# A change to a kernel

A Trainium2 kernel in Tile for eight cores. Each change is traced through the code before it is run; then its result is given, and at the end why.

## The inputs

From the reference program:

~~~python
kernel_name = 'mk_hybrid_d1_jaxref_r8_314518'
~~~

The reference program's inputs, by name, type and shape, before any split over the cores:

~~~text
L0_attn_a_x: bfloat16 [1, 2048, 128]
L0_attn_a_W_K: bfloat16 [16, 64, 128]
L0_attn_a_W_Q: bfloat16 [16, 64, 128]
L0_attn_a_W_V: bfloat16 [16, 64, 128]
L0_attn_a_W_O: bfloat16 [128, 1024]
L0_attn_b_w_qkv: bfloat16 [384, 128]
L0_attn_b_b_qkv: bfloat16 [384]
L0_attn_b_w_out: bfloat16 [128, 128]
L0_attn_b_b_out: bfloat16 [128]
L0_ffn_w_red: bfloat16 [128, 16]
L0_ffn_wg: bfloat16 [8, 16]
L0_ffn_w1: bfloat16 [8, 128, 512]
L0_ffn_b1: bfloat16 [8, 512]
L0_ffn_w2: bfloat16 [8, 512, 128]
L0_ffn_b2: bfloat16 [8, 128]
~~~

## The kernel

This version passes the check below.

~~~python
from contextlib import ExitStack
import concourse.bass as bass
from concourse import mybir
from concourse.kernels.custom_comms.mesh import (
    tile_mesh_allgather_device,
    tile_mesh_alltoall_device,
)
F32 = mybir.dt.float32
BF = mybir.dt.bfloat16
U32 = mybir.dt.uint32
AF = mybir.ActivationFunctionType
ALU = mybir.AluOpType
AX = mybir.AxisListType
CORES = ("core_a", "core_b", "hbm")
GROUPS = [list(range(8))]
def input_shard_spec():
    return {
        "L0_attn_a_W_K": (CORES, None, None),
        "L0_attn_a_W_Q": (CORES, None, None),
        "L0_attn_a_W_V": (CORES, None, None),
    }
def kernel(tc, ins, outs):
    with ExitStack() as ctx:
        _build(ctx, tc, ins, outs)
H = mybir.dt.float16
I32 = mybir.dt.int32
ET = mybir.EngineType
PLAN = """
n a:h a:gelu n n a:y13 c:pa2 a:sel0 c:pa3 a:sel1 c:pow a:pow c:xn a:xn c:tr a:tr c:xb a:xb c:lg a:qkv a:E c:gate b
a:pst c:h2 a:st c:y0 a:S0 c:y1 a a:S1 c:y2 a a:S2 c:y3 a a:S3 c:pow a c:xn a:prefix c:tr a c:xb a:pc2
c:qkv a:cx c:E a:pct c:pst a:cxT c:st a:pob c:S0 a:pow a:xn c c:S2 a:tr c a c:prefix a:gate
"""
S4_SAFE = (75.0 / 16.0) ** 4
def _build(ctx, tc, ins, outs):
    nc = tc.nc
    out = outs[0]
    x = ins["L0_attn_a_x"]
    sb = ctx.enter_context(tc.tile_pool(name="sb", bufs=1))
    wk = ctx.enter_context(tc.tile_pool(name="wk", bufs=3))
    psS = ctx.enter_context(tc.tile_pool(name="psS", bufs=2, space=bass.MemoryType.PSUM))
    psZ = ctx.enter_context(tc.tile_pool(name="psZ", bufs=2, space=bass.MemoryType.PSUM))
    psM = ctx.enter_context(tc.tile_pool(name="psM", bufs=1, space=bass.MemoryType.PSUM))
    psD = ctx.enter_context(tc.tile_pool(name="psD", bufs=1, space=bass.MemoryType.PSUM))
    def s_tile(nm, dt=F32):
        return psS.tile([128, 2, 512 if dt == F32 else 1024], dt, tag="s", name=nm)
    def z_tile(nm):
        return [psZ.tile([128, 512], F32, tag="z", name=f"{nm}_{h}") for h in range(2)]
    def m_tile(nm, dt=F32):
        return psM.tile([128, 512 if dt == F32 else 1024], dt, tag="m", name=nm)
    def d_tile(nm, dt=F32):
        return psD.tile([128, 512 if dt == F32 else 1024], dt, tag="d", name=nm)
    mm = nc.tensor.matmul
    tr = nc.tensor.transpose
    V = nc.vector
    stt = nc.vector.scalar_tensor_tensor
    nc.scalar.preload_act_table_set("natural_log_exp_and_others")
    xs = sb.tile([128, 16, 128], BF, name="xs")
    xv = x[0, :, :].rearrange("(j b p) d -> j p b d", j=4, p=128)
    wqkv_a = sb.tile([128, 3, 128], BF, name="wqkv_a")
    load = nc.sync.dma_start
    load(out=xs[:, 0:4, :], in_=xv[0])
    for i, nm in enumerate(("L0_attn_a_W_Q", "L0_attn_a_W_K", "L0_attn_a_W_V")):
        load(out=wqkv_a[:, i, :], in_=ins[nm].rearrange("h e d -> (h e) d"))
    for j in range(1, 4):
        load(out=xs[:, 4 * j : 4 * j + 4, :], in_=xv[j])
    wo = sb.tile([128, 8, 128], BF, name="wo")
    load(out=wo[:], in_=ins["L0_attn_a_W_O"].rearrange("m (c f) -> m c f", c=8))
    wred = sb.tile([128, 16], BF, name="wred")
    load(out=wred[:], in_=ins["L0_ffn_w_red"][:, :])
    wg = sb.tile([8, 16], BF, name="wg")
    load(out=wg[:], in_=ins["L0_ffn_wg"][:, :])
    w1r = sb.tile([128, 8, 512], BF, name="w1r")
    w1b = sb.tile([128, 8, 512], BF, name="w1b")
    w2 = sb.tile([128, 8, 4, 128], BF, name="w2")
    w1d, w2d = ins["L0_ffn_w1"], ins["L0_ffn_w2"]
    load(out=w1r[0:1, :, :], in_=ins["L0_ffn_b1"][:, :].unsqueeze(0))
    for hf in range(2):
        es = slice(4 * hf, 4 * hf + 4)
        load(out=w1r[1:128, es, :], in_=w1d[es, 1:128, :].rearrange("e d f -> d e f"))
        load(out=w1b[1:128, es, :], in_=w1d[es, 0, :].partition_broadcast(127))
    pid_sp = nc.sync.partition_id()
    xo = sb.tile([128, 2, 128], BF, name="xo")
    for j in range(4):
        load(out=xo[64 * (j % 2) : 64 * (j % 2) + 64, j // 2, :],
             in_=x[0, bass.ds(pid_sp * 64 + 512 * j, 64), :])
    for e in range(8):
        load(out=w2[:, e], in_=w2d[e].rearrange("(k p) d -> p k d", p=128))
    b2r = sb.tile([128, 1024], BF, name="b2r")
    wl = sb.tile([128, 3, 128], BF, name="wl")
    load(out=wl[:], in_=ins["L0_attn_b_w_qkv"].rearrange("(c o) d -> o c d", c=3))
    bl = sb.tile([128, 3], BF, name="bl")
    load(out=bl[:], in_=ins["L0_attn_b_b_qkv"].rearrange("(c o) -> o c", c=3))
    wob = sb.tile([128, 128], BF, name="wob")
    load(out=wob[:], in_=ins["L0_attn_b_w_out"][:, :])
    bob = sb.tile([128, 128], BF, name="bob")
    load(out=bob[:], in_=ins["L0_attn_b_b_out"][:].partition_broadcast(128))
    wz = sb.tile([128, 512], BF, name="wz")
    V.memset(wz[:], 0.0)
    idf = sb.tile([128, 128], F32, name="idf")
    V.memset(idf[:], 0.0)
    nc.gpsimd.affine_select(out=idf[:], in_=idf[:], compare_op=ALU.not_equal, fill=1.0, base=0,
                            pattern=[[-1, 128]], channel_multiplier=1)
    idb = sb.tile([128, 128], BF, name="idb")
    idh = sb.tile([128, 128], H, name="idh")
    epsc = sb.tile([128, 1], F32, name="epsc")
    V.memset(epsc[:], 1e-5)
    mhalf = sb.tile([128, 8], F32, name="mhalf")
    V.memset(mhalf[:], -0.5)
    neg1 = sb.tile([128, 1], F32, name="neg1")
    V.memset(neg1[:], -1.0)
    e8 = sb.tile([128, 8], F32, name="e8")
    V.memset(e8[:], 2.718281828459045)
    V.memset(b2r[:], 0.0)
    zsm = sb.tile([128, 32], BF, name="zsm")
    V.memset(zsm[:], 0.0)
    load(out=w1b[0:1, :, :], in_=zsm[:])
    onesf = sb.tile([128, 128], F32, name="onesf")
    V.memset(onesf[:], 1.0)
    caus = sb.tile([128, 2, 128], BF, name="caus")
    V.memset(caus[:], 1.0)
    nc.gpsimd.affine_select(out=caus[:], in_=caus[:], compare_op=ALU.is_ge, fill=0.0, base=0,
                            pattern=[[0, 2], [1, 128]], channel_multiplier=-1)
    VV = sb.tile([128, 16, 2, 65], H, name="VV")
    nc.gpsimd.memset(VV[:, :, :, 64:65], 1.0)
    wT = sb.tile([128, 3, 128], BF, name="wT")
    xT = sb.tile([128, 2048], H, name="xT")
    QT = sb.tile([128, 2048], H, name="QT")
    KT = sb.tile([128, 2048], H, name="KT")
    def prep_stats(js):
        n = 4 * len(js)
        nm = "".join(map(str, js))
        st = wk.tile([128, n, 6], F32, tag=f"st{n}", name=f"st{nm}_{len(recv)}")
        s = wk.tile([128, 4, n], F32, tag=f"lns{n}", name=f"lns{nm}_{len(recv)}")
        r = wk.tile([128, 2, n], F32, tag=f"lnr{n}", name=f"lnr{nm}_{len(recv)}")
        d, v = s[:, 0, :], s[:, 1, :]
        def bn(k):
            V.bn_stats(out=st[:, k, :], in_=xs[:, 4 * js[0] + k, :])
        def small(fast):
            V.tensor_sub(d, st[:, :, 1], st[:, :, 4])
            V.tensor_add(v, st[:, :, 2], st[:, :, 5])
            V.tensor_add(s[:, 3, :], st[:, :, 1], st[:, :, 4])
            stt(out=d, in0=d, scalar=32.0, in1=d, op0=ALU.mult, op1=ALU.mult)
            V.tensor_add(v, v, d)
            if fast:
                nc.scalar.activation(s[:, 2, :], v, AF.Ln, scale=1.0 / 128, bias=epsc[:])
                nc.scalar.activation(r[:, 0, :], s[:, 2, :], AF.Exp, scale=-0.5)
            else:
                V.tensor_scalar(out=s[:, 2, :], in0=v, scalar1=1.0 / 128, scalar2=1e-5, op0=ALU.mult, op1=ALU.add)
                nc.gpsimd.tensor_tensor(out=r[:, 0, :], in0=s[:, 2, :], in1=mhalf[:, 0:n], op=ALU.pow)
        def nmr():
            stt(out=r[:, 1, :], in0=s[:, 3, :], scalar=-0.5, in1=r[:, 0, :], op0=ALU.mult, op1=ALU.mult)
        return r, bn, small, nmr
    def prep_apply(j, r, k0, engs):
        xn = wk.tile([128, 4, 128], H, tag="xn", name=f"xn{j}_{len(recv)}")
        for b in range(4):
            if engs[b] is nc.scalar:
                nc.scalar.activation(xn[:, b, :], xs[:, 4 * j + b, :], AF.Identity, scale=r[:, 0, k0 + b : k0 + b + 1],
                                     bias=r[:, 1, k0 + b : k0 + b + 1])
            else:
                engs[b].tensor_scalar(out=xn[:, b, :], in0=xs[:, 4 * j + b, :], scalar1=r[:, 0, k0 + b : k0 + b + 1],
                                      scalar2=r[:, 1, k0 + b : k0 + b + 1], op0=ALU.mult, op1=ALU.add)
        return xn
    def prep_xT(j, xn, mk):
        pt = mk(f"pt{j}_{len(recv)}", H)
        for b in range(4):
            tr(pt[:, 128 * b : 128 * b + 128], xn[:, b, :], idh[:])
        yield
        V.tensor_copy(xT[:, 512 * j : 512 * j + 512], pt[:, 0:512])
    def prep_qk(j, i, dst, mk, copies):
        cs = slice(512 * j, 512 * j + 512)
        pq = mk(f"pqk{j}_{i}_{len(recv)}")
        mm(pq[:], wT[:, i, :], xT[:, cs], start=True, stop=True)
        yield
        for eng, lo, hi in copies:
            (eng.copy if eng is nc.scalar else eng.tensor_copy)(dst[:, 512 * j + lo : 512 * j + hi], pq[:, lo:hi])
    def prep_v(j, mk):
        pv = mk(f"pv{j}_{len(recv)}")
        for b in range(4):
            mm(pv[:, 128 * b : 128 * b + 128], xT[:, 512 * j + 128 * b : 512 * j + 128 * b + 128], wT[:, 2, :],
               start=True, stop=True, skip_group_check=True)
        yield
        V.tensor_copy(VV[:, 4 * j : 4 * j + 4, :, 0:64], pv[:].rearrange("p (b h e) -> p b h e", b=4, h=2))
    def run(gen):
        try:
            while True:
                next(gen)
        except StopIteration as e:
            return e.value
    def s1_tile(nm, dt=F32):
        return s_tile(nm, dt)[:, 0, :]
    def prep(j, mk):
        r, bn, small, nmr = prep_stats((j,))
        for k in range(4):
            bn(k)
        small(True)
        nmr()
        run(prep_xT(j, prep_apply(j, r, 0, [V] * 4), mk))
        run(prep_qk(j, 0, QT, mk, [(V, 0, 512)]))
        run(prep_qk(j, 1, KT, mk, [(V, 0, 512)]))
        run(prep_v(j, mk))
    recv = []
    send = [sb.tile([128, 512], H, name=f"send{j}") for j in range(4)]
    def slow_attention(send2):
        for j in range(4):
            prep(j, m_tile)
        pcm = m_tile("pcm", BF)
        tr(pcm[:, 0:128], caus[:, 0, :], idb[:])
        cneg = sb.tile([128, 128], F32, name="cneg")
        V.tensor_scalar(out=cneg[:], in0=pcm[:, 0:128], scalar1=-1.0, scalar2=1e30, op0=ALU.add, op1=ALU.mult)
        for j in range(4):
            zn = wk.tile([128, 4, 2, 64], H, tag="zn", bufs=2, name=f"szn{j}")
            for q4 in range(4):
                qb = 4 * j + q4
                for h in range(2):
                    hr_ = slice(64 * h, 64 * h + 64)
                    S = wk.tile([128, 2048], F32, tag="sS", bufs=1, name=f"sS{qb}_{h}")
                    for kc in range(0, qb + 1, 4):
                        w = 128 * min(4, qb + 1 - kc)
                        ps = m_tile(f"sps{qb}_{h}_{kc}")
                        mm(ps[:, 0:w], QT[hr_, 128 * qb : 128 * qb + 128], KT[hr_, 128 * kc : 128 * kc + w],
                           start=True, stop=True)
                        V.tensor_copy(S[:, 128 * kc : 128 * kc + w], ps[:, 0:w])
                    n = 128 * (qb + 1)
                    V.tensor_add(S[:, n - 128 : n], S[:, n - 128 : n], cneg[:])
                    mxs = wk.tile([128, 3], F32, tag="mxs", name=f"smx{qb}_{h}")
                    V.tensor_reduce(out=mxs[:, 0:1], in_=S[:, 0:n], axis=AX.X, op=ALU.max)
                    V.tensor_scalar(out=mxs[:, 1:2], in0=mxs[:, 0:1], scalar1=-0.125, scalar2=None, op0=ALU.mult)
                    P = wk.tile([128, 2048], BF, tag="sP", bufs=1, name=f"sP{qb}_{h}")
                    nc.scalar.activation(P[:, 0:n], S[:, 0:n], AF.Exp, scale=0.125, bias=mxs[:, 1:2],
                                         accum_out=mxs[:, 2:3])
                    zz = d_tile(f"szz{qb}_{h}")
                    for kb in range(qb + 1):
                        pp = m_tile(f"spp{qb}_{h}_{kb}", BF)
                        tr(pp[:, 0:128], P[:, 128 * kb : 128 * kb + 128], idb[:])
                        PT = wk.tile([128, 128], BF, tag="sPT", bufs=2, name=f"sPT{qb}_{h}_{kb}")
                        V.tensor_copy(PT[:], pp[:, 0:128])
                        mm(zz[:, 0:64], PT[:], VV[:, kb, h, 0:64], start=(kb == 0), stop=(kb == qb))
                    V.reciprocal(mxs[:, 0:1], mxs[:, 2:3])
                    V.tensor_scalar(out=zn[:, q4, h, :], in0=zz[:, 0:64], scalar1=mxs[:, 0:1], scalar2=None,
                                    op0=ALU.mult)
            pz = m_tile(f"spz{j}", H)
            for q4 in range(4):
                tr(pz[:, 128 * q4 : 128 * q4 + 128], zn[:, q4].rearrange("p h e -> p (h e)"), idh[:])
            V.tensor_copy(send2[j][:], pz[:, 0:512])
    def exchange(j, src, stream):
        rv = sb.tile([128, 8, 64], H, name="recv" + stream)
        tile_mesh_alltoall_device(tc, rv[:], src[:].rearrange("p (s t) -> p s t", s=8),
                                  replica_groups=GROUPS, stream=stream)
        recv.append(rv)
    ZW = 80
    off = (0, ZW - 65)
    vflat = VV[:].rearrange("p k h e -> p k (h e)")
    units = [(j, kb) for j in range(4) for kb in range(4 * j + 4)]
    Ss, Ps, zs, norms = {}, {}, {}, []
    def score(i):
        j, kb = units[i]
        c0 = max(0, kb - 4 * j)
        w = 512 - 128 * c0
        S = Ss[i] = s_tile(f"S{i}")
        for h in range(2):
            mm(S[:, h, 0:w], KT[64 * h : 64 * h + 64, 128 * kb : 128 * kb + 128],
               QT[64 * h : 64 * h + 64, 512 * j + 128 * c0 : 512 * j + 512], start=True, stop=True)
    def soft(i):
        j, kb = units[i]
        c0 = max(0, kb - 4 * j)
        w = 512 - 128 * c0
        P = Ps[i] = wk.tile([128, 2, 512], BF, tag="P", bufs=5, name=f"P{i}")
        nc.scalar.activation(P[:, :, 0:w], Ss.pop(i)[:, :, 0:w], AF.Exp, scale=0.125)
        if kb >= 4 * j:
            V.tensor_mul(P[:, :, 0:128], P[:, :, 0:128], caus[:])
    def values(i):
        j, kb = units[i]
        c0 = max(0, kb - 4 * j)
        if kb == 0:
            zs[j] = z_tile(f"z{j}")
        z, P = zs[j], Ps.pop(i)
        for h in range(2):
            for qb in range(c0, 4):
                mm(z[h][:, ZW * qb : ZW * qb + ZW], P[:, h, 128 * (qb - c0) : 128 * (qb - c0) + 128],
                   vflat[:, kb, (130 - ZW) * h : (130 - ZW) * h + ZW], start=(kb == 0 and qb == 0), stop=(kb == 4 * j + qb), skip_group_check=True)
        if kb == 4 * j + 3:
            norms.append(normalise(j))
    def normalise(j):
        zv = [zs[j][h][:, 0 : 4 * ZW].rearrange("p (q e) -> p q e", q=4) for h in range(2)]
        rl = wk.tile([128, 2, 4], F32, tag="rl", name=f"rl{j}")
        zn = wk.tile([128, 4, 2, 64], H, tag="zn", bufs=2, name=f"zn{j}")
        for h in range(2):
            V.reciprocal(rl[:, h, :], zv[h][:, :, off[h] + 64])
            V.tensor_mul(zn[:, :, h, :], zv[h][:, :, off[h] : off[h] + 64],
                         rl[:, h, :].unsqueeze(2).to_broadcast([128, 4, 64]))
        yield
        pz = m_tile(f"pz{j}", H)
        for qb in range(4):
            tr(pz[:, 128 * qb : 128 * qb + 128], zn[:, qb].rearrange("p h e -> p (h e)"), idh[:])
        yield
        V.tensor_copy(send[j][:], pz[:, 0:512])
        exchange(j, send[j], f"a{j}")
    def step(gens):
        while gens:
            try:
                return next(gens[0])
            except StopIteration:
                gens.pop(0)
        return 1
    badi = sb.tile([128, 1], I32, name="badi")
    def flag_g():
        Mh = sb.tile([128, 2, 128], BF, name="Mh")
        for h in range(2):
            pm = m_tile(f"pm{h}")
            mm(pm[:, 0:128], wqkv_a[64 * h : 64 * h + 64, 0, :], wqkv_a[64 * h : 64 * h + 64, 1, :], start=True,
               stop=True)
            yield
            V.tensor_copy(Mh[:, h, :], pm[:, 0:128])
            yield 1
        pm2 = m_tile("pm2")
        for h in range(2):
            mm(pm2[:, 128 * h : 128 * h + 128], Mh[:, h, :], Mh[:, h, :], start=True, stop=True,
               skip_group_check=True)
        yield
        sqc = sb.tile([128, 256], F32, name="sqc")
        sqj = sb.tile([128, 2, 128], F32, name="sqj")
        sq4 = sb.tile([128, 2], F32, name="sq4")
        V.tensor_copy(sqc[:], pm2[:, 0:256])
        V.tensor_mul(sqj[:].rearrange("p a b -> p (a b)"), sqc[:], sqc[:])
        V.tensor_reduce(out=sq4[:], in_=sqj[:], axis=AX.X, op=ALU.add)
        yield 1
        pm3 = m_tile("pm3")
        mm(pm3[:, 0:2], onesf[:], sq4[:], start=True, stop=True)
        yield
        badf = sb.tile([128, 2], F32, name="badf")
        badm = sb.tile([128, 1], F32, name="badm")
        V.tensor_scalar(out=badf[:], in0=pm3[:, 0:2], scalar1=S4_SAFE, scalar2=0.0, op0=ALU.is_lt, op1=ALU.is_equal)
        V.tensor_reduce(out=badm[:], in_=badf[:], axis=AX.X, op=ALU.max)
        badg = sb.tile([128, 8, 1], F32, name="badg")
        tile_mesh_allgather_device(tc, badg[:], badm[:], "R p f -> S p R f", replica_groups=GROUPS, stream="bad")
        yield 1
        flags.append(badg)
    flags = []
    c64 = sb.tile([128, 64], H, name="c64")
    nc.gpsimd.memset(c64[:], 1.0)
    for g in range(2):
        nc.gpsimd.affine_select(out=c64[64 * g : 64 * g + 64, :], in_=c64[64 * g : 64 * g + 64, :],
                                compare_op=ALU.is_ge, fill=0.0, base=0,
                                pattern=[[1, 64]], channel_multiplier=-1)
    hm = sb.tile([128, 16], F32, name="hm")
    nc.gpsimd.memset(hm[:], 1.0)
    nc.gpsimd.affine_select(out=hm[:], in_=hm[:], compare_op=ALU.is_ge, fill=0.0, base=0,
                            pattern=[[-8, 16]], channel_multiplier=1)
    nc.gpsimd.affine_select(out=hm[:], in_=hm[:], compare_op=ALU.is_ge, fill=0.0, base=7,
                            pattern=[[8, 16]], channel_multiplier=-1)
    hr = sb.tile([128, 4], F32, name="hr")
    V.tensor_reduce(out=hr[:], in_=hm[:].rearrange("p (g i) -> p i g", i=4), axis=AX.X, op=ALU.add)
    row0 = sb.tile([128, 128], BF, name="row0")
    nc.gpsimd.memset(row0[:], 0.0)
    nc.gpsimd.memset(row0[0:1, :], 1.0)
    iota8 = sb.tile([128, 8], F32, name="iota8")
    nc.gpsimd.iota(iota8[:], pattern=[[1, 8]], base=0, channel_multiplier=0, allow_small_or_imprecise_dtypes=True)
    W1 = sb.tile([128, 8, 512], H, name="W1")
    def w1_g():
        for e in range(8):
            nc.gpsimd.tensor_tensor(out=W1[:, e, :], in0=w1r[:, e, :], in1=w1b[:, e, :], op=ALU.subtract)
            yield
    load(out=b2r[0:1, :], in_=ins["L0_ffn_b2"].rearrange("e d -> (e d)").unsqueeze(0))
    xnt = {}
    for nm in ("m1b0", "lb0", "m2b0", "m1b1", "lb1", "m2b1"):
        xnt[nm] = sb.tile([128, 128], F32, name="xn_" + nm)
        nc.gpsimd.memset(xnt[nm][:, 0:1], 1.0)
    va2 = []
    for b in range(2):
        va = sb.tile([128, 2, 16, 9], H, name=f"va{b}")
        nc.gpsimd.memset(va[:], 0.0)
        for g in range(2):
            nc.gpsimd.memset(va[64 * g : 64 * g + 64, g, :, 8:9], 1.0)
        va2.append(va)
    before = sb.tile([128, 8, 8], F32, name="before")
    nc.gpsimd.memset(before[:], 1.0)
    nc.gpsimd.affine_select(out=before[:], in_=before[:], compare_op=ALU.is_gt, fill=0.0, base=0,
                            pattern=[[1, 8], [-1, 8]], channel_multiplier=0)
    Wm = sb.tile([128, 2, 9, 2], F32, name="Wm")
    pid_pool = nc.gpsimd.partition_id()
    nc.gpsimd.memset(Wm[:], 0.0)
    nc.gpsimd.memset(Wm[:, 1, 0:8, 0:1], 1.0)
    nc.gpsimd.memset(Wm[:, :, 8:9, 0:1], 1.0)
    for g in range(2):
        nc.gpsimd.tensor_copy(Wm[:, g, 0:8, g], before[:, bass.ds(pid_pool, 1), :].rearrange("p o c -> p (o c)"))
    sta = [sb.tile([128, 9, 18], F32, name=f"sta{b}") for b in range(2)]
    for b in range(2):
        nc.gpsimd.memset(sta[b][:, 8, :], 0.0)
    woT = sb.tile([128, 8, 128], BF, name="woT")
    G = sb.tile([128, 8], F32, name="G")
    wlT = sb.tile([128, 4, 128], H, name="wlT")
    def out_w():
        for hf in range(2):
            po = m_tile(f"po{hf}", BF)
            for c in range(4):
                tr(po[:, 128 * c : 128 * c + 128], wo[:, 4 * hf + c, :], idb[:])
            yield
            V.tensor_copy(woT[:, 4 * hf : 4 * hf + 4, :].rearrange("p a b -> p (a b)"), po[:, 0:512])
            yield 1
    def gate_w():
        wgf = sb.tile([8, 16], F32, name="wgf")
        sq = sb.tile([8, 16], F32, name="sq")
        nw = sb.tile([8, 2], F32, name="nw")
        V.tensor_copy(wgf[:], wg[:])
        V.tensor_mul(sq[:], wgf[:], wgf[:])
        V.tensor_reduce(out=nw[:, 0:1], in_=sq[:], axis=AX.X, op=ALU.add)
        V.tensor_scalar_max(nw[:, 0:1], nw[:, 0:1], 1e-8)
        nc.gpsimd.tensor_tensor(out=nw[:, 1:2], in0=nw[:, 0:1], in1=mhalf[0:8, 0:1], op=ALU.pow)
        yield 1
        pg = m_tile("pg", BF)
        tr(pg[0:16, 0:128], wred[:], idb[:])
        yield
        wredT = sb.tile([16, 128], F32, name="wredT")
        V.tensor_copy(wredT[:], pg[0:16, 0:128])
        yield 1
        wredC = sb.tile([16, 128], F32, name="wredC")
        V.tensor_scalar(out=wredC[:], in0=wredT[:], scalar1=wredT[:, 0:1], scalar2=None, op0=ALU.subtract)
        V.tensor_scalar(out=wgf[:], in0=wgf[:], scalar1=nw[:, 1:2], scalar2=None, op0=ALU.mult)
        yield 1
        pg2 = m_tile("pg2")
        tr(pg2[0:16, 0:8], wgf[:], idf[0:8, 0:8])
        yield
        wgT = sb.tile([16, 8], F32, name="wgT")
        V.tensor_copy(wgT[:], pg2[0:16, 0:8])
        yield 1
        pg3 = m_tile("pg3")
        mm(pg3[:, 0:8], wredC[:], wgT[:], start=True, stop=True)
        yield
        V.tensor_copy(G[:], pg3[:, 0:8])
        yield 1
    def lin_w(mk):
        wl2 = sb.tile([128, 3, 128], H, name="wl2")
        wlc = sb.tile([128, 3], F32, name="wlc")
        V.tensor_copy(wlc[:], wl[:, :, 0])
        for c in range(3):
            V.tensor_scalar(out=wl2[:, c, :], in0=wl[:, c, :], scalar1=wlc[:, c : c + 1], scalar2=None,
                            op0=ALU.subtract)
        V.tensor_scalar_add(wl2[:, 0:2, 0], bl[:, 0:2], 1.0)
        V.tensor_copy(wl2[:, 2:3, 0], bl[:, 2:3])
        wobh = sb.tile([128, 128], H, name="wobh")
        V.tensor_copy(wobh[:], wob[:])
        yield
        pl = mk("pl", H)
        for c in range(3):
            tr(pl[:, 128 * c : 128 * c + 128], wl2[:, c, :], idh[:])
        tr(pl[:, 384:512], wobh[:], idh[:])
        yield
        V.tensor_copy(wlT[:].rearrange("p a b -> p (a b)"), pl[:, 0:512])
        yield
    pfx = ""
    def out_proj(b, mk):
        pa = mk(pfx + f"pa{b}")
        for j in (2 * b, 2 * b + 1):
            p0 = 64 * (j % 2)
            for c in range(8):
                mm(pa[p0 : p0 + 64, 0:128], recv[j][:, c, :], woT[:, c, :], start=(c == 0), stop=(c == 7),
                   skip_group_check=True)
            yield "pa%d" % j
        x1 = sb.tile([128, 128], F32, name=pfx + f"x1_{b}")
        V.tensor_add(x1[:], pa[:, 0:128], xo[:, b, :])
        return x1[:]
    def norm(src, nm, mk):
        xn = xnt[nm[-4:] if nm[-4:] in xnt else nm[-3:]]
        st = wk.tile([128, 6], F32, tag="st1", name=pfx + nm + "st")
        ag = wk.tile([128, 4], F32, tag="ag1", name=pfx + nm + "ag")
        V.bn_stats(out=st[:], in_=src)
        V.bn_aggr(out=ag[:, 0:2], in_=st[:])
        V.tensor_scalar_add(ag[:, 2:3], ag[:, 1:2], 1e-5)
        nc.gpsimd.tensor_tensor(out=ag[:, 3:4], in0=ag[:, 2:3], in1=mhalf[:, 0:1], op=ALU.pow)
        yield "pow"
        V.tensor_scalar(out=xn[:, 1:128], in0=src[:, 1:128], scalar1=ag[:, 0:1], scalar2=ag[:, 3:4],
                        op0=ALU.subtract, op1=ALU.mult)
        yield "xn"
        t = mk(nm + "xT")
        tr(t[:, 0:128], xn[:], idf[:])
        yield "tr"
        xb = wk.tile([128, 128], H, tag="xb" + nm[-2:], name=pfx + nm + "xb")
        V.tensor_copy(xb[:], t[:, 0:128])
        return t, xb
    def gate(t, nm, copy):
        xf = wk.tile([128, 128], F32, tag="xf", name=pfx + nm + "xf")
        copy(xf[:], t[:, 0:128])
        yield
        lg = t[:, 128:136]
        mm(lg, xf[:], G[:], start=True, stop=True, skip_group_check=True)
        mx = wk.tile([128, 8], F32, tag="mx", name=pfx + nm + "mx")
        ix = wk.tile([128, 8], U32, tag="ix", name=pfx + nm + "ix")
        u = wk.tile([128, 8], F32, tag="u", name=pfx + nm + "u")
        eu = wk.tile([128, 8], F32, tag="eu", name=pfx + nm + "eu")
        sm = wk.tile([128, 3], F32, tag="sm", name=pfx + nm + "sm")
        g = wk.tile([128, 8], F32, tag="g", name=pfx + nm + "g")
        oh = wk.tile([128, 8], H, tag="oh", name=pfx + nm + "oh")
        yield
        V.max(out=mx[:], in_=lg)
        V.tensor_scalar(out=u[:], in0=lg, scalar1=mx[:, 0:1], scalar2=None, op0=ALU.subtract)
        nc.gpsimd.tensor_tensor(out=eu[:], in0=e8[:], in1=u[:], op=ALU.pow)
        V.max_index(out=ix[:], in_max=mx[:], in_values=lg)
        V.tensor_copy(sm[:, 0:1], ix[:, 0:1])
        V.tensor_scalar(out=oh[:], in0=iota8[:], scalar1=sm[:, 0:1], scalar2=None, op0=ALU.is_equal)
        def weights():
            V.tensor_reduce(out=sm[:, 1:2], in_=eu[:], axis=AX.X, op=ALU.add)
            V.reciprocal(sm[:, 2:3], sm[:, 1:2])
            V.tensor_scalar(out=g[:], in0=oh[:], scalar1=sm[:, 2:3], scalar2=None, op0=ALU.mult)
            return g
        return oh, weights
    def moe_masked(src, nm, mk, dst, mk2=None):
        t, xb = yield from norm(src, nm, mk)
        oh, weights = yield from gate(t, nm, V.tensor_copy)
        yield "gate"
        xm = sb.tile([128, 8, 128], H, name=pfx + nm + "xm")
        for hf in range(2):
            bc = mk(f"{nm}bc{hf}")
            for i in range(4):
                e = 4 * hf + i
                mm(bc[:, 128 * i : 128 * i + 128], oh[:, e : e + 1].to_broadcast([128, 128]), idh[:],
                   start=True, stop=True, skip_group_check=True)
            yield
            V.tensor_mul(xm[:, 4 * hf : 4 * hf + 4, :], bc[:].rearrange("p (e t) -> p e t", e=4),
                         xb[:].unsqueeze(1).to_broadcast([128, 4, 128]))
            yield
        g = weights()
        hp = mk(nm + "h")
        for f in range(4):
            for e in range(8):
                mm(hp[:, 128 * f : 128 * f + 128], W1[:, e, 128 * f : 128 * f + 128], xm[:, e, :],
                   start=(f == 0 and e == 0), stop=(e == 7), skip_group_check=True)
            yield "h" if f == 3 else None
        hs = wk.tile([128, 512], H, tag="hm", bufs=1, name=pfx + nm + "hs")
        nc.scalar.activation(hs[:], hp[:], AF.Gelu)
        yield "gelu"
        halves = [sb.tile([128, 128], F32, name=f"{pfx}{nm}half{i}") for i in range(2)]
        accs = [src, None]
        both = mk2(nm + "y") if mk2 else None
        ys = []
        def experts(eg):
            y = both[:, eg, :] if both is not None else mk(f"{nm}y{eg}")[:]
            ys.append(y)
            mm(y, row0[:], b2r[:, 512 * eg : 512 * eg + 512], start=True, stop=False, skip_group_check=True)
            for f in range(4):
                mm(y.rearrange("p (e d) -> p e d", e=4), hs[:, 128 * f : 128 * f + 128],
                   w2[:, 4 * eg : 4 * eg + 4, f, :], start=False, stop=(f == 3), skip_group_check=True)
                if f % 2:
                    yield "y%d%d" % (eg, f)
        def select(eg):
            for i in range(4):
                e = 4 * eg + i
                yi, ge, k = ys[eg][:, 128 * i : 128 * i + 128], g[:, e : e + 1], i % 2
                if accs[k] is None:
                    V.tensor_scalar(out=halves[k][:], in0=yi, scalar1=ge, scalar2=None, op0=ALU.mult)
                else:
                    stt(out=halves[k][:], in0=yi, scalar=ge, in1=accs[k], op0=ALU.mult, op1=ALU.add)
                accs[k] = halves[k][:]
            return "sel%d" % eg
        yield from experts(0)
        if both is not None:
            yield from experts(1)
        yield select(0)
        if both is None:
            yield from experts(1)
        yield select(1)
        if dst is None:
            dst = sb.tile([128, 128], F32, name=f"{pfx}{nm}o")[:]
        V.tensor_add(dst, accs[0], accs[1])
        return dst
    def moe_dense(src, nm, mk, dst):
        t, xb = yield from norm(src, nm, mk)
        zt = z_tile(nm + "y")
        hps = []
        def hidden(pr):
            hp = s_tile(f"{nm}h{pr}")
            for i in range(2):
                for f in range(4):
                    mm(hp[:, i, 128 * f : 128 * f + 128], W1[:, 2 * pr + i, 128 * f : 128 * f + 128], xb[:],
                       start=True, stop=True, skip_group_check=True)
            hps.append(hp)
        gt = gate(t, nm, nc.scalar.copy)
        next(gt)
        yield "xb"
        hidden(0)
        next(gt)
        yield "lg"
        hidden(1)
        for pr in range(4):
            mm(zt[pr % 2][:, 256 * (pr // 2) : 256 * (pr // 2) + 256], row0[:], b2r[:, 256 * pr : 256 * pr + 256],
               start=(pr < 2), stop=False, skip_group_check=True)
        oh, weights = run(gt)
        yield "gate"
        hss = []
        def act(pr):
            hs = wk.tile([128, 2, 512], H, tag="hd", bufs=4, name=f"{nm}hs{pr}")
            nc.scalar.activation(hs[:], hps[pr][:], AF.Gelu)
            hss.append(hs)
        act(0)
        act(1)
        hidden(2)
        yield "h2"
        act(2)
        g = weights()
        acc = src
        def y(e):
            c = 256 * (e // 4) + 128 * (e % 2)
            return zt[e // 2 % 2][:, c : c + 128]
        def select(pr, acc):
            for e in (2 * pr, 2 * pr + 1):
                if e == 7 and dst is not None:
                    na = dst
                else:
                    na = wk.tile([128, 128], F32, tag="acc" + nm[-2:], name=f"{pfx}{nm}acc{e}")[:]
                stt(out=na, in0=y(e), scalar=g[:, e : e + 1], in1=acc, op0=ALU.mult, op1=ALU.add)
                acc = na
            return acc
        for pr in range(4):
            for e in (2 * pr, 2 * pr + 1):
                for f in range(4):
                    mm(y(e), hss[pr][:, e % 2, 128 * f : 128 * f + 128], w2[:, e, f, :], start=False, stop=(f == 3),
                       skip_group_check=True)
            if pr == 0:
                hidden(3)
                act(3)
            yield "y%d" % pr
            if pr:
                acc = select(pr - 1, acc)
        return select(3, acc)
    def lin_attn(b, x2, mk, mk2, scores):
        nm = f"{pfx}lb{b}"
        t0, xb = yield from norm(x2, nm, mk)
        x2b = sb.tile([128, 128], F32, name=pfx + f"x2b{b}")
        nc.gpsimd.tensor_tensor(out=x2b[:], in0=x2, in1=bob[:], op=ALU.add)
        yield "xb"
        t = mk2(nm + "qkv")
        mm(t[:, 256:512], xb[:], wlT[:, 1:3, :].rearrange("p a b -> p (a b)"), start=True, stop=True,
           skip_group_check=True)
        for c in range(2):
            mm(t[:, 128 * c : 128 * c + 128], wlT[:, c, :], xb[:], start=True, stop=True, skip_group_check=True)
        E = sb.tile([128, 384], F32, name=pfx + nm + "E")
        kt = sb.tile([128, 128], H, name=pfx + nm + "kt")
        qkT = sb.tile([128, 2, 128], H, name=pfx + nm + "qkT")
        va = va2[b]
        yield "qkv"
        nc.scalar.activation(E[:, 256:384], t[:, 256:384], AF.Exp, bias=neg1[:])
        nc.scalar.activation(E[:, 0:256], t[:, 0:256], AF.Exp, bias=neg1[:])
        for g in range(2):
            V.tensor_copy(va[64 * g : 64 * g + 64, g, :, 0:8],
                          t[64 * g : 64 * g + 64, 384:512].rearrange("p (h e) -> p h e", h=16))
        stt(out=kt[:], in0=E[:, 256:384], scalar=1.0, in1=t[:, 256:384], op0=ALU.min, op1=ALU.max)
        stt(out=qkT[:].rearrange("p a b -> p (a b)"), in0=E[:, 0:256], scalar=1.0, in1=t[:, 0:256],
            op0=ALU.min, op1=ALU.max)
        yield "E"
        pst = mk(nm + "pst")
        mm(pst[:, 0:288], kt[:], va[:].rearrange("p g h e -> p (g h e)"), start=True, stop=True)
        yield "pst"
        Qx = sb.tile([128, 4, 128], H, name=pfx + nm + "Qx")
        stm = sb.tile([128, 2, 16, 9], F32, name=pfx + nm + "stm")
        st = sb.tile([128, 2, 9], F32, name=pfx + nm + "st_")
        V.tensor_mul(stm[:], pst[:, 0:288].rearrange("p (g h e) -> p g h e", g=2, h=16),
                     hm[:].unsqueeze(1).unsqueeze(3).to_broadcast([128, 2, 16, 9]))
        V.tensor_reduce(out=st[:], in_=stm[:].rearrange("p g h e -> p g e h"), axis=AX.X, op=ALU.add)
        tile_mesh_allgather_device(tc, sta[b][:, 0:8, :], st[:].rearrange("p g e -> p (g e)"), "R p f -> S p R f",
                                   replica_groups=GROUPS, stream=pfx + f"st{b}")
        for i in range(4):
            V.tensor_scalar(out=Qx[:, i, :], in0=qkT[:, 0, :], scalar1=hr[:, i : i + 1], scalar2=None, op0=ALU.mult)
        yield "st"
        A = sb.tile([128, 16, 64], BF, name=pfx + nm + "A")
        for rgs, view in scores(nm):
            if rgs[0]:
                yield
            for k, rg in enumerate(rgs):
                gs = slice(32 * rg, 32 * rg + 32)
                for par in range(2):
                    ts = slice(64 * par, 64 * par + 64)
                    mm(view[64 * par : 64 * par + 64, k, 0:256], qkT[gs, 1, ts], Qx[gs, :, ts],
                       start=True, stop=True, skip_group_check=True, tile_position=(32 * rg, 64 * par))
            n = len(rgs)
            yield "S%d" % rgs[0]
            V.tensor_mul(A[:, 4 * rgs[0] : 4 * rgs[0] + 4 * n, :].rearrange("p (k i) t -> p k i t", k=n),
                         view[:, :, 0:256].rearrange("p k (i t) -> p k i t", t=64),
                         c64[:].unsqueeze(1).unsqueeze(1).to_broadcast([128, n, 4, 64]))
        yield
        pc = mk(nm + "pc")
        for par in range(2):
            for h in range(16):
                mm(pc[64 * par : 64 * par + 64, 9 * h : 9 * h + 9], A[:, h, :], va[:, par, h, :],
                   start=(h == 0), stop=False, skip_group_check=True)
        yield "prefix"
        if b:
            carry()
        sw = sb.tile([128, 2, 18, 9], F32, name=pfx + nm + "sw")
        V.tensor_mul(sw[:], sta[b][:].rearrange("p c (g e) -> p (c g) e", g=2).unsqueeze(1)
                     .to_broadcast([128, 2, 18, 9]),
                     Wm[:].rearrange("p a c g -> p a (c g)").unsqueeze(3).to_broadcast([128, 2, 18, 9]))
        pre = sb.tile([128, 2, 9], F32, name=pfx + nm + "pre")
        V.tensor_reduce(out=pre[:], in_=sw[:].rearrange("p a c e -> p a e c"), axis=AX.X, op=ALU.add)
        Sx = sb.tile([128, 2, 16, 9], BF, name=pfx + nm + "Sx")
        V.tensor_mul(Sx[:], pre[:].unsqueeze(2).to_broadcast([128, 2, 16, 9]),
                     hm[:].unsqueeze(1).unsqueeze(3).to_broadcast([128, 2, 16, 9]))
        yield
        for par in range(2):
            mm(pc[64 * par : 64 * par + 64, 0:144], qkT[:, 0, 64 * par : 64 * par + 64],
               Sx[:, par].rearrange("p h e -> p (h e)"), start=False, stop=True, skip_group_check=True)
        yield "pc2"
        den = sb.tile([128, 16], F32, name=pfx + nm + "den")
        rden = sb.tile([128, 16], F32, name=pfx + nm + "rden")
        cx = sb.tile([128, 128], H, name=pfx + nm + "cx")
        pcv = pc[:, 0:144].rearrange("p (h e) -> p h e", e=9)
        V.tensor_scalar_add(den[:], pcv[:, :, 8], 1e-6)
        V.reciprocal(rden[:], den[:])
        V.tensor_mul(cx[:].rearrange("p (h e) -> p h e", h=16), pcv[:, :, 0:8],
                     rden[:].unsqueeze(2).to_broadcast([128, 16, 8]))
        yield "cx"
        pct = mk(nm + "pct", H)
        tr(pct[:, 0:128], cx[:], idh[:])
        yield "pct"
        cxT = sb.tile([128, 128], H, name=pfx + nm + "cxT")
        V.tensor_copy(cxT[:], pct[:, 0:128])
        yield "cxT"
        pob = mk(nm + "pob")
        mm(pob[:, 0:128], cxT[:], wlT[:, 3, :], start=True, stop=True)
        yield "pob"
        x3 = sb.tile([128, 128], F32, name=pfx + nm + "x3")
        V.tensor_add(x3[:], pob[:, 0:128], x2b[:])
        return x3[:]
    def scores_d(nm):
        for rg in range(4):
            t = d_tile(f"{nm}pS{rg}")
            yield (rg,), t[:].unsqueeze(1)
    def scores_s(nm):
        for pr in range(2):
            t = s_tile(f"{nm}pS{pr}")
            yield (2 * pr, 2 * pr + 1), t
    def finish(b, x4):
        fin = sb.tile([128, 8, 128], BF, name=pfx + f"fin{b}")
        tile_mesh_allgather_device(tc, fin[:], x4, "R p f -> S p R f", replica_groups=GROUPS, stream=pfx + f"fin{b}")
        ov = out[0, 1024 * b : 1024 * b + 1024, :].rearrange("(g c t) d -> g t c d", g=2, c=8)
        for g in range(2):
            (nc.scalar if b and g else nc.sync).dma_start(out=ov[g], in_=fin[64 * g : 64 * g + 64])
    def carry():
        V.tensor_reduce(out=sta[1][:, 8, 0:9], in_=sta[0][:].rearrange("p c (g e) -> p e c g", g=2), axis=AX.XY,
                        op=ALU.add)
    x4 = [sb.tile([128, 128], BF, name=f"x4_{b}") for b in range(2)]
    def chain_a():
        yield
        nmr23()
        xn2 = prep_apply(2, r23, 0, [V, V, nc.gpsimd, nc.gpsimd])
        xn3 = prep_apply(3, r23, 4, [nc.gpsimd] * 4)
        yield
        yield
        for j, xn in ((2, xn2), (3, xn3)):
            gens = [prep_xT(j, xn, d_tile), prep_qk(j, 0, QT, d_tile, [(V, 0, 512)]),
                    prep_qk(j, 1, KT, d_tile, [(V, 0, 512)]), prep_v(j, d_tile)]
            for gen in gens[0 : 4 if j == 2 else 3]:
                yield from gen
                yield
        x1 = yield from out_proj(0, d_tile)
        x2 = yield from moe_masked(x1, "m1b0", d_tile, None, s_tile)
        x3 = yield from lin_attn(0, x2, d_tile, d_tile, scores_d)
        x4_ = yield from moe_masked(x3, "m2b0", d_tile, x4[0][:])
        finish(0, x4_)
    def chain_b():
        yield from prep_qk(1, 1, KT, m_tile, [(V, 0, 512)])
        yield 1
        yield from prep_v(1, m_tile)
        yield 1
        for gen in (out_w(), gate_w()):
            yield from gen
        yield from prep_v(3, m_tile)
        yield 1
        for gen in (lin_w(m_tile), flag_g()):
            yield from gen
    def chain_c():
        y1 = yield from out_proj(1, m_tile)
        y2 = yield from moe_dense(y1, "m1b1", m_tile, None)
        y3 = yield from lin_attn(1, y2, m_tile, s1_tile, scores_s)
        y4 = yield from moe_dense(y3, "m2b1", m_tile, x4[1][:])
        finish(1, y4)
    def warm(n):
        t = z_tile(f"warm{len(warms)}")[0]
        warms.append(n)
        for _ in range(n):
            mm(t[:], wz[:, 0:128], wz[:], start=True, stop=True, skip_group_check=True)
    warms = []
    with tc.manual_schedule(engines={ET.PE, ET.Activation, ET.DVE, ET.Pool}):
        warm(8)
        tr_w = m_tile("pw", BF)
        r0, bn0, small0, nmr0 = prep_stats((0,))
        r1, bn1, small1, nmr1 = prep_stats((1,))
        r23, bn23, small23, nmr23 = prep_stats((2, 3))
        for k in range(4):
            bn0(k)
        small0(True)
        V.tensor_copy(idh[:], idf[:])
        V.tensor_copy(idb[:], idf[:])
        for k in range(2):
            bn1(k)
        nmr0()
        for i in range(3):
            tr(tr_w[:, 128 * i : 128 * i + 128], wqkv_a[:, i, :], idb[:])
        xn0 = prep_apply(0, r0, 0, [V, nc.scalar, V, nc.scalar])
        warm(2)
        V.tensor_copy(wT[:].rearrange("p a b -> p (a b)"), tr_w[:, 0:384])
        for k in range(2, 4):
            bn1(k)
        run(prep_xT(0, xn0, d_tile))
        warm(2)
        small1(True)
        run(prep_qk(0, 0, QT, s1_tile, [(nc.scalar, 0, 512)]))
        run(prep_qk(0, 1, KT, s1_tile, [(V, 0, 128), (V, 128, 512)]))
        nmr1()
        warm(2)
        score(0)
        xn1 = prep_apply(1, r1, 0, [V] * 4)
        run(prep_v(0, m_tile))
        warm(1)
        score(1)
        soft(0)
        run(prep_xT(1, xn1, d_tile))
        soft(1)
        warm(1)
        score(2)
        warm(1)
        run(prep_qk(1, 0, QT, m_tile, [(V, 0, 512)]))
        for k in range(4):
            bn23(k)
        soft(2)
        score(3)
        values(0)
        for k in range(4, 8):
            bn23(k)
        soft(3)
        score(4)
        small23(False)
        values(1)
        ca, cb, cw = [chain_a()], [chain_b()], [w1_g()]
        N = len(units)
        todo = [2, 3]
        at = {"a": None, "c": None}
        clean = 1
        for i in range(4, N):
            soft(i)
            todo.append(i)
            if i + 1 < N:
                score(i + 1)
            while len(todo) > 2:
                v = todo.pop(0)
                values(v)
                if units[v][1] == 4 * units[v][0] + 3:
                    step(norms)
                    break
            if norms:
                if clean and i >= 8:
                    step(norms)
                else:
                    clean = step(cb)
            else:
                clean = step(cb)
            if at["a"] != "h":
                at["a"] = step(ca)
            if i >= 5:
                step(cw)
        for v in todo:
            values(v)
        while cb:
            step(cb)
        cc = [chain_c()]
        order = {"a": ca, "c": cc, "n": norms}
        for word in PLAN.split():
            if word[0] == "w":
                warm(int(word[1:]))
            elif word[0] == "b":
                V.tensor_reduce(out=badi[0:1, :], in_=flags[0][0:1].rearrange("p a b -> p (a b)"), axis=AX.X,
                                op=ALU.max)
            elif word[1:]:
                while at[word[0]] != word[2:]:
                    at[word[0]] = step(order[word[0]])
                    assert order[word[0]], word
            else:
                at[word[0]] = step(order[word[0]])
        assert not norms
        while ca or cc:
            step(cc)
            step(ca)
    bad = nc.values_load(badi[0:1, 0:1], engines=[ET.PE, ET.Activation, ET.DVE, ET.Pool, ET.SP], min_val=0, max_val=1)
    with tc.If(bad > 0):
        send2 = [sb.tile([128, 512], H, name=f"slow_send{j}") for j in range(4)]
        slow_attention(send2)
        recv.clear()
        pfx = "slow_"
        for j in range(4):
            exchange(j, send2[j], f"slow_a{j}")
        x3 = run(lin_attn(0, run(moe_masked(run(out_proj(0, d_tile)), "m1b0", d_tile, None)), d_tile, d_tile, scores_d))
        y3 = run(lin_attn(1, run(moe_masked(run(out_proj(1, d_tile)), "m1b1", d_tile, None)), d_tile, d_tile, scores_d))
        for b, v in enumerate((x3, y3)):
            run(moe_masked(v, f"m2b{b}", d_tile, x4[b][:]))
            finish(b, x4[b][:])
~~~

## The check

Each version is built for the chip and then run in the instruction-level simulator with its race detector on. The run must end, and the outputs must be finite and agree with the reference within bounds. A version can fail by a data race, a semaphore race, a deadlock, NaN or inf, wrong values, a read of memory that it has not written, or a refusal by the build. The simulator fills memory that was never written with NaN and refuses most reads of bytes that still belong to an earlier tile. Tile gives a tile its slot at its first write; tiles of one tag take their slots in the order in which the code first writes them, while other ready work may be reordered; a deadlock over slots is found when the kernel is built.

## Change 1, to the kernel above

~~~diff
--- before.py
+++ after.py
@@ -26,9 +26,11 @@
 I32 = mybir.dt.int32
 ET = mybir.EngineType
 PLAN = """
-n a:h a:gelu n n a:y13 c:pa2 a:sel0 c:pa3 a:sel1 c:pow a:pow c:xn a:xn c:tr a:tr c:xb a:xb c:lg a:qkv a:E c:gate b
-a:pst c:h2 a:st c:y0 a:S0 c:y1 a a:S1 c:y2 a a:S2 c:y3 a a:S3 c:pow a c:xn a:prefix c:tr a c:xb a:pc2
-c:qkv a:cx c:E a:pct c:pst a:cxT c:st a:pob c:S0 a:pow a:xn c c:S2 a:tr c a c:prefix a:gate
+n c:pa2 w3 a:gelu n n a:y13 a:sel0 c:pa3 c:pow a:sel1 w7 a:pow c:xn a:xn c:tr a:tr c:xb a:xb c:lg a:qkv a:E c:gate b
+a:pst c:h2 a:st c:y0 a:S0 c:y1 a a:S1 c:y2 a a:S2 c:y3 a a:S3 c:pow a:prefix a:pc2 c:xn
+c:tr a:cx c:xb a:pct c:qkv a:cxT c:E a:pob w1 c:pst a:pow w1 c:st a:xn c:S0 w2 a:tr c w2 c:S2 a:xf w2 c:prefix a:lg c:pc2 a:gate
+w2 c:cx a:bc0 c:pct a:xm0 c:cxT w1 a:bc1 c:pob a:xm1 c:pow a:h0 a:h1 c:xn a:h2 c:tr a:h c:xb a:gelu c:lg a:y03 c:gate a:sel0
+c:h2 a:y13 c:y0 a:sel1
 """
 S4_SAFE = (75.0 / 16.0) ** 4
 def _build(ctx, tc, ins, outs):
@@ -480,7 +482,7 @@
     def gate(t, nm, copy):
         xf = wk.tile([128, 128], F32, tag="xf", name=pfx + nm + "xf")
         copy(xf[:], t[:, 0:128])
-        yield
+        yield "xf"
         lg = t[:, 128:136]
         mm(lg, xf[:], G[:], start=True, stop=True, skip_group_check=True)
         mx = wk.tile([128, 8], F32, tag="mx", name=pfx + nm + "mx")
@@ -490,7 +492,7 @@
         sm = wk.tile([128, 3], F32, tag="sm", name=pfx + nm + "sm")
         g = wk.tile([128, 8], F32, tag="g", name=pfx + nm + "g")
         oh = wk.tile([128, 8], H, tag="oh", name=pfx + nm + "oh")
-        yield
+        yield "lg"
         V.max(out=mx[:], in_=lg)
         V.tensor_scalar(out=u[:], in0=lg, scalar1=mx[:, 0:1], scalar2=None, op0=ALU.subtract)
         nc.gpsimd.tensor_tensor(out=eu[:], in0=e8[:], in1=u[:], op=ALU.pow)
@@ -514,26 +516,25 @@
                 e = 4 * hf + i
                 mm(bc[:, 128 * i : 128 * i + 128], oh[:, e : e + 1].to_broadcast([128, 128]), idh[:],
                    start=True, stop=True, skip_group_check=True)
-            yield
+            yield "bc%d" % hf
             V.tensor_mul(xm[:, 4 * hf : 4 * hf + 4, :], bc[:].rearrange("p (e t) -> p e t", e=4),
                          xb[:].unsqueeze(1).to_broadcast([128, 4, 128]))
-            yield
+            yield "xm%d" % hf
         g = weights()
         hp = mk(nm + "h")
         for f in range(4):
             for e in range(8):
                 mm(hp[:, 128 * f : 128 * f + 128], W1[:, e, 128 * f : 128 * f + 128], xm[:, e, :],
                    start=(f == 0 and e == 0), stop=(e == 7), skip_group_check=True)
-            yield "h" if f == 3 else None
+            yield "h" if f == 3 else "h%d" % f
         hs = wk.tile([128, 512], H, tag="hm", bufs=1, name=pfx + nm + "hs")
         nc.scalar.activation(hs[:], hp[:], AF.Gelu)
         yield "gelu"
         halves = [sb.tile([128, 128], F32, name=f"{pfx}{nm}half{i}") for i in range(2)]
         accs = [src, None]
-        both = mk2(nm + "y") if mk2 else None
         ys = []
         def experts(eg):
-            y = both[:, eg, :] if both is not None else mk(f"{nm}y{eg}")[:]
+            y = mk2(f"{nm}y{eg}")[:, 0, :] if mk2 else mk(f"{nm}y{eg}")[:]
             ys.append(y)
             mm(y, row0[:], b2r[:, 512 * eg : 512 * eg + 512], start=True, stop=False, skip_group_check=True)
             for f in range(4):
@@ -552,10 +553,10 @@
                 accs[k] = halves[k][:]
             return "sel%d" % eg
         yield from experts(0)
-        if both is not None:
+        if mk2:
             yield from experts(1)
         yield select(0)
-        if both is None:
+        if not mk2:
             yield from experts(1)
         yield select(1)
         if dst is None:
@@ -675,15 +676,6 @@
             V.tensor_mul(A[:, 4 * rgs[0] : 4 * rgs[0] + 4 * n, :].rearrange("p (k i) t -> p k i t", k=n),
                          view[:, :, 0:256].rearrange("p k (i t) -> p k i t", t=64),
                          c64[:].unsqueeze(1).unsqueeze(1).to_broadcast([128, n, 4, 64]))
-        yield
-        pc = mk(nm + "pc")
-        for par in range(2):
-            for h in range(16):
-                mm(pc[64 * par : 64 * par + 64, 9 * h : 9 * h + 9], A[:, h, :], va[:, par, h, :],
-                   start=(h == 0), stop=False, skip_group_check=True)
-        yield "prefix"
-        if b:
-            carry()
         sw = sb.tile([128, 2, 18, 9], F32, name=pfx + nm + "sw")
         V.tensor_mul(sw[:], sta[b][:].rearrange("p c (g e) -> p (c g) e", g=2).unsqueeze(1)
                      .to_broadcast([128, 2, 18, 9]),
@@ -693,7 +685,14 @@
         Sx = sb.tile([128, 2, 16, 9], BF, name=pfx + nm + "Sx")
         V.tensor_mul(Sx[:], pre[:].unsqueeze(2).to_broadcast([128, 2, 16, 9]),
                      hm[:].unsqueeze(1).unsqueeze(3).to_broadcast([128, 2, 16, 9]))
-        yield
+        if not b:
+            carry()
+        yield "prefix"
+        pc = mk(nm + "pc")
+        for par in range(2):
+            for h in range(16):
+                mm(pc[64 * par : 64 * par + 64, 9 * h : 9 * h + 9], A[:, h, :], va[:, par, h, :],
+                   start=(h == 0), stop=False, skip_group_check=True)
         for par in range(2):
             mm(pc[64 * par : 64 * par + 64, 0:144], qkT[:, 0, 64 * par : 64 * par + 64],
                Sx[:, par].rearrange("p h e -> p (h e)"), start=False, stop=True, skip_group_check=True)
~~~

### Trace

1. The diff in order.
   - `PLAN` is rewritten. `c:pa2` moves ahead of the second and third `n`. `w3`, `w7` and other warm-ups are added, `a:h` goes, and the tail grows to cover the second masked MoE. It decides the order in which tiles of tags s, z, m and d are first written.
   - `gate` names two yields `"xf"` and `"lg"`.
   - `moe_masked` names the yields `bc%d`, `xm%d` and `h%d`.
   - `both` (one s tile of two banks) becomes one s tile per expert group, plane 0 only.
   - `lin_attn`: `sw`, `pre` and `Sx` move ahead of the `pc` matmuls. The yield before them goes, and `"prefix"` now precedes `pc`.
   - `carry()` moves from b=1 to b=0, after `Sx`.

2. `carry()` first. It reads `sta[0]` and writes `sta[1][:, 8, 0:9]`. Is that row written before b=1 reads it? In the plan `a:prefix` (line 2) precedes `c:prefix` (line 3), and in the slow branch `lin_attn(0,...)` runs before `lin_attn(1,...)`. Row 8 of `sta[0]` is a zero memset and rows 0:8 come from its all-gather, issued before `yield "st"`. The b=1 all-gather writes rows 0:8 of `sta[1]` only. The b=1 `sw` multiply comes later on VectorE, with Tile's dependency, so it sees the carried row. Values are unchanged.

3. The accumulation in `pc`. For par 0 and par 1, `start=(h == 0)` falls on partitions 0-63 and 64-127, different quadrants. By the Trainium skill's PSUM page `first_mm` clears bits only in the quadrants it writes, so the two groups do not disturb each other. Columns 9..143 find clear bits and overwrite, then the `Sx` matmul with `start=False` adds. All of these are consecutive on TensorE. Only the position of the VectorE work changed, and this closes.

4. The split `y` tiles. `mk2(...)[:, 0, :]` is [128, 512] F32, one bank. Tag s has `bufs=2`. Groups 0 and 1 of `m1b0` take the two slots after S38 and S39 have been read by `soft`. The next s tile is `hidden(0)`, written after `c:xb`; `a:sel1` comes earlier in the plan, so both y tiles have been read by then. `a:y13` walks y01, y03, y11, y13 and `a:sel0` follows, as the code yields them. This closes.

5. State of chain a at the start of the plan. The loop runs i=4..39, 36 trips. Chain a has 3 yields, then 8 (j=2), 6 (j=3), 2 (`pa0`, `pa1`), 3 (pow, xn, tr), 3 (xf, lg, gate), 4 (bc0, xm0, bc1, xm1) and 4 (h0, h1, h2, h): 33. So `"h"` is reached at about i=36 and dropping `a:h` costs nothing.

6. State of `norms` at the start of the plan. The last unit is (3, 15), i=39. At the end of the loop `todo` still holds it, and `for v in todo: values(v)` appends `normalise(3)` there. The generator has two yields, so three `n` words run it:
   - first `n`: the reciprocals and `tensor_mul`, which read z3;
   - second `n`: `pz = m_tile(f"pz{j}", H)` and four transposes into it;
   - third `n`: `V.tensor_copy(send[j][:], pz[:, 0:512])` and `exchange(j, ...)`, which appends `recv[3]`.

   The new plan has exactly three `n` words, so `assert not norms` is met.

7. Order of the m tag at the head of the plan: `n c:pa2 w3 a:gelu n n a:y13 a:sel0 c:pa3 c:pow`. Chain c opens with `out_proj(1, m_tile)`, where `pa = mk(pfx + f"pa{b}")` gives the m tile `pa1`. For j=2, p0=0, the eight matmuls write `pa[0:64, 0:128]`, then `yield "pa2"`. So `pa1` takes its slot at `c:pa2`. The pool is `psM` with `bufs=1`, and `m_tile` uses the single `tag="m"`.

8. Can `pa1` give the slot back before the second `n`? Its remaining accesses are the j=3 matmuls into `pa[64:128, ...]`, traced at `c:pa3`, and `V.tensor_add(x1[:], pa[:, 0:128], xo[:, b, :])`, traced when chain c goes on towards `"pow"`. Both come after the two later `n` words. Yet `pz3`, same tag, is first written at the second `n`. It needs the only m slot while `pa1` has accesses outstanding.

9. Does some reordering save it? The j=3 matmuls read `recv[3]`, filled by the exchange of `send[3]`, which is copied from `pz3`. So `pz3` waits for the release of `pa1`, the release waits for the j=3 matmuls and the add, and those wait for data derived from `pz3`. The cycle is in the data, whatever the engine order. The `manual_schedule` block over PE and DVE adds a second one: the transposes into `pz3` stand ahead of the `c:pa3` matmuls on TensorE. In the old plan `n n` came before `c:pa2`, so `pz3` had been copied out before `pa1` opened. Nothing in the new text closes this.

10. Remaining places, briefly.
    - Warm-ups write z tiles. `w3` and `w7` come after the first `n` has read z3 and before `zt` of `m1b1` is written. `w1` after `c:E` follows `c:pow`, by which time `select(3)` of `m1b1` has read `zt`. The last `w` precedes the second dense MoE's `zt`. These close.
    - `moe_dense` calls `next(gt)` twice and then `run(gt)`, so the renamed yields are swallowed.
    - On tag d, the transpose tile `t` of `m2b0` is last read by `V.max_index` before `"gate"`, and `bc0` follows. This closes.

11. Forecast. `carry`, `pc`, the y tiles and the z warm-ups hold. The one fault is certain on every schedule: with one m slot, `pa1` is held across the transposes of `pz3` that its own second half depends on. The slot allocation cannot complete, and the build should report it as a deadlock before any values exist.

Verdict before the run: it deadlocks (chance of passing: 3 in 100).

### Result

The version deadlocked.

~~~text
concourse.bass_interp.DeadlockException: Deadlock detected!
Tile pz3_1197 (needed by I-1198, InstMatmult from kernel.py::296) is waiting for a slot of tag 'm' of pool 'psM' (bufs=1); all of that tag's slots are held by pa1_1181.
If the tiles on a line above must be live at the same time, raise bufs= for their tag or give some of them another tag.
Core 0, ins I-1199, InstMatmult from kernel.py::296 deadlocked waiting for instruction I-1198, InstMatmult from kernel.py::296 to start in instruction I-1199
Core 0, ins I-1200, InstMatmult from kernel.py::296 deadlocked waiting for instruction I-1199, InstMatmult from kernel.py::296 to start in instruction I-1200
Core 0, ins I-1202, InstTensorCopy from kernel.py::298 deadlocked waiting for instruction I-1199, InstMatmult from kernel.py::296 to complete in instruction I-1202
Core 0, ins I-1202, InstTensorCopy from kernel.py::298 deadlocked waiting for instruction I-1201, InstMatmult from kernel.py::296 to complete in instruction I-1202
Core 0, ins I-1202, InstTensorCopy from kernel.py::298 deadlocked waiting for instruction I-1200, InstMatmult 
~~~

## Trying a fix

Steps 7 to 9 found this fault. The message's `pz3_1197`, needed by I-1198, is their `pz3`, and `pa1_1181` is their `pa1`, alone in tag `m` of `psM` (`bufs=1`). A repair must trace `c:pa2` only after the third `n`, which copies `pz3` out.

~~~diff
--- before.py
+++ after.py
@@ -27,5 +27,5 @@
 ET = mybir.EngineType
 PLAN = """
-n c:pa2 w3 a:gelu n n a:y13 a:sel0 c:pa3 c:pow a:sel1 w7 a:pow c:xn a:xn c:tr a:tr c:xb a:xb c:lg a:qkv a:E c:gate b
+n w3 a:gelu n n c:pa2 a:y13 a:sel0 c:pa3 c:pow a:sel1 w7 a:pow c:xn a:xn c:tr a:tr c:xb a:xb c:lg a:qkv a:E c:gate b
 a:pst c:h2 a:st c:y0 a:S0 c:y1 a a:S1 c:y2 a a:S2 c:y3 a a:S3 c:pow a:prefix a:pc2 c:xn
 c:tr a:cx c:xb a:pct c:qkv a:cxT c:E a:pob w1 c:pst a:pow w1 c:st a:xn c:S0 w2 a:tr c w2 c:S2 a:xf w2 c:prefix a:lg c:pc2 a:gate
~~~

`pz3` is now written and copied out before `pa1` is first written, and `recv[3]` comes from an exchange traced before `c:pa3`. The move adds no tile and no bytes. The remaining labels follow the yields in order, and tags `s`, `z` and `d` always release a slot before its next writer. The main risk is a second fault, hidden so far, in the moved prefix work or the longer tail. Chance of passing: 88 in 100.

The patched version passed the check.

The pass confirms that the moved word ends the build's stall and that no second fault shows in the rest of the new plan; the patched version was not run on a chip. "must trace `c:pa2` only after the third `n`" is too strong: to end the cycle, `pz3` only has to be first written before `pa1`, so a place between the second and the third `n` closes no cycle either, though no run tried it. The patch gives up `c:pa2` ahead of `a:gelu` and the transposes.

## Why change 1 failed

The rule comes from the check's statement on slots: a tile takes its slot at its first write, and tiles of one tag are first written in code order. With one slot, everything that the holder's last access depends on has to be possible without the next tile of the tag. Before the change `n n` stood ahead of `c:pa2`, so `pz3` was traced through its copy-out before `pa1` opened.

On a chip. The build stops while the instructions are being ordered, so no program exists and nothing reaches a chip.

The trace in hindsight. Steps 7 to 9 decided it. Recounted: 40 units and 36 trips from i=4; chain a yields 3+8+6+2+3+3+4+4 = 33, so `"h"` falls at i=36; `normalise(3)` needs three `n` words. The moved `carry()`, the reordered `pc`, the single-plane y tiles, the renamed yields and all the added warm-ups remain in the patched version, so those doubts are settled together for the simulator, though no run tested one of them alone.

To carry over. When a plan string moves a step that opens a tile of a one-slot tag, list every later access of that tile and check that none of them waits, through data or through the fixed order of an engine's instructions, for another tile of the tag that is first written after it.
